# A change to a kernel

A Trainium2 kernel in raw Bass. Each change is traced through the code before it is run; then its result is given, and at the end why.

## The inputs

From the reference program:

~~~python
kernel_name = 'mk_flamingo_gated_d2_seqx_r4_1506d0'
~~~

The reference program's inputs, by name, type and shape:

~~~text
x: float32 [8, 256, 1024]
ctx_4096: float32 [8, 256, 1024]
g_xattn: float32 [2]
g_ffn: float32 [2]
L0_ffn_gate_w: float32 [16, 1024]
L0_ffn_u: float32 [1792, 1024]
L0_ffn_g: float32 [1792, 1024]
L0_ffn_d: float32 [1024, 1792]
L1_xattn_Wq: float32 [1024, 1024]
L1_xattn_bq: float32 [1024]
L1_xattn_Wk: float32 [1024, 1024]
L1_xattn_bk: float32 [1024]
L1_ffn_w_gate: float32 [512, 1024]
L1_ffn_s_wgate: float32 [512]
L1_ffn_w_up: float32 [512, 1024]
L1_ffn_s_wup: float32 [512]
L1_ffn_w_down: float32 [1024, 512]
L1_ffn_s_wdown: float32 [1024]
L1_ffn_inv_gate: float32 [1024]
L1_ffn_inv_up: float32 [1024]
L1_ffn_inv_inter: float32 [512]
~~~

## The kernel

This version passes the check below. Parts that the changes do not touch are left out, as marked.

~~~python
from contextlib import ExitStack, contextmanager
import numpy as np
import concourse.bass as bass
from concourse import mybir
from concourse.alu_op_type import AluOpType as ALU
F32 = mybir.dt.float32
F32R = mybir.dt.float32r
BF16 = mybir.dt.bfloat16
I32 = mybir.dt.int32
U32 = mybir.dt.uint32
ACT = mybir.ActivationFunctionType
AX_X = mybir.AxisListType.X
P = 128
B, L, D = 8, 256, 1024
TILES = B * L // P
KD = D // P
EPS = 1e-5
TOPK = int(2 * np.log(L))
LOWEST = -3.0e38
# ... lines 20 to 30 left out
def split_product(pe, out, a, b, first=True, last=True):
    pe.matmul(out, a[0], b[0], start=first, stop=False)
    pe.matmul(out, a[0], b[1], start=False, stop=False)
    return pe.matmul(out, a[1], b[0], start=False, stop=last)
def full_product(pe, out, a, b, first=True, last=True):
    return pe.matmul(out, a, b, start=first, stop=last)
def at_least(eng, sem, n):
    if not isinstance(n, int) or n > 0:
        eng.wait_ge(sem, n)
# ... lines 40 to 64 stand in the diff
        def sb(name, shape, dt=F32):
            return ctx_.enter_context(nc.sbuf_tensor("la_" + name, shape, dt))
        held = ctx_.enter_context(phase_semaphores(nc, reuse=True))
        def sem(name):
            return held("la_" + name)
        bank = [ctx_.enter_context(nc.psum_tensor(f"la_bank{i}", [P, 512], F32)) for i in range(8)]
        tab = sb("tab", [P, TABLE_COLS])
        v_raw = sb("v_raw", [P, 2, 2, C])
        q_n = sb("q_n", [P, 2, C])
        vs = sb("v_spec", [P, 2, 5, C])
        prod = sb("prod", [P, 4, C])
        cs = sb("cross", [P, 2, C])
        corr = sb("corr", [P, 4, L])
        wt = sb("wt", [P, 4, L])
        rest = sb("rest", [P, L])
        top = sb("top", [P, 4, 16])
        neg_max = sb("neg_max", [P, 4])
        spare = sb("spare", [P, 1])
        nextv = sb("nextv", [P, 8])
        wsum = sb("wsum", [P, 4])
        wrec = sb("wrec", [P, 4])
# ... lines 86 to 110 stand in the diff
        scales_after.signal_with(sem)
        x_in = sem("x_in")
        v_in = [sem(f"v_in{h}") for h in range(2)]
        block = ctx_.enter_context(nc.Block())
        U = 2 * B
        halfsl = lambda h: slice(h * C, (h + 1) * C)
        def steps(eng, step):
            def one(u, b, h):
                def on(off):
                    if isinstance(u, int) and not 0 <= u + off < U:
                        return None
                    return u + off, b + (h + off) // 2, (h + off) % 2
                step(on, b + 2 if h == 1 and not (isinstance(b, int) and b + 2 >= B) else None)
# ... lines 124 to 129 left out
                one(u, u // 2, u % 2)
        @block.sync
        def _(sp):
            def load_x(b):
                at_least(sp, x_in, 16 * b)
                sp.dma_start(X[:, bass.ds(2 * b, 2), :], x[bass.ds(b, 1)].rearrange("o (j p) d -> p (o j) d", p=P)).then_inc(x_in, 16)
            def load_v(u, b, h):
                at_least(sp, s["spec_v2"], u - 1)
                src = ctx[bass.ds(b, 1), :, h * C:(h + 1) * C].rearrange("o (j p) c -> p (o j) c", p=P)
# ... lines 139 to 147 stand in the diff
                sp.dma_start(produced[bass.ds(tile * P, P), :], zeros[:]).then_inc(s["filled"], 16)
            sp.wait_ge(s["zeroed"], 1)
            FEWEST = 2 * B * L // P
            with sp.Fori(1, B - 2) as b:
                for h in range(2):
                    load_v(2 * b + h, b, h)
                    fill(2 * b + (FEWEST - 2 + h))
                load_x(b + 2)
            sp.dma_start(Wk_home[:], Wk.rearrange("(k p) n -> p k n", p=P)).then_inc(s["Wk_in"], 16)
# ... lines 157 to 161 left out
            sp.wait_ge(s["filled"], 16 * (MAX_TILES - FEWEST))
            sp.wait_ge(s["Wk_in"], 16)
        @block.gpsimd
        def _(pool):
            pool.memset(ident[:], 1.0).then_inc(s["pchain"], 1)
            pool.wait_ge(s["pchain"], 1)
            pool.affine_select(out=ident[:], in_=ident[:], compare_op=ALU.is_equal, fill=0.0, base=0,
                               pattern=[[-1, P]], channel_multiplier=1).then_inc(s["consts"], 1)
            pool.memset(no_first[:], 1.0).then_inc(s["pchain"], 1)
            pool.wait_ge(s["pchain"], 2)
            pool.memset(no_first[0:1, :], 0.0).then_inc(s["consts"], 1)
            scales_after.prepare(pool)
# ... lines 174 to 179 stand in the diff
                pool.tensor_tensor(cs[:, 0, :], prod[:, 0, :], prod[:, 1, :], ALU.add).then_inc(s["sums"], 1)
                at_least(pool, s["prods"], 4 * u + 4)
                pool.tensor_tensor(cs[:, 1, :], prod[:, 2, :], prod[:, 3, :], ALU.subtract).then_inc(s["sums"], 1)
            def o_sum(u, i):
                at_least(pool, s["out_pe"], u)
                at_least(pool, s["oprods"], 8 * u + 2 * i + 2)
                a = 2 * (i % 2)
# ... lines 187 to 198 stand in the diff
                    norm.on_pool(pool, due)
            steps(pool, step)
        @block.scalar
        def _(act):
            act.wait_ge(s["gate_in"], 16)
            act.activation(tg[:], graw[:], ACT.Tanh).then_inc(s["tgd"], 1)
            act.wait_ge(s["consts"], 2)
            def normalise(u, b, h, j):
                at_least(act, s["spec_q"], u)
                tile = 2 * b + j
                xs = X[:, bass.ds(tile, 1), halfsl(h)]
                act.wait_ge(norm.ready, b + 1)
                scale, bias = norm.scale[:, bass.ds(tile, 1)], norm.shift[:, bass.ds(tile, 1)]
                act.activation(q_n[:, j, :], xs, ACT.Identity, scale=scale, bias=bias).then_inc(s["q_ready"], 1)
            def spectra(u, h, odd):
                if not odd:
                    at_least(act, s["spec_v1"], u + 1)
                    at_least(act, s["oprods"], 8 * (u - 1))
                    act.activation(vs[:, h, 0, :], bank[2][:], ACT.Copy)
                    act.activation(vs[:, h, 1, :], bank[2][:], ACT.Copy).then_inc(s["achain"], 1)
                    act.activation(vs[:, h, 2, :], bank[3][:], ACT.Copy, scale=no_first[:, 0:1])
                    at_least(act, s["achain"], u + 1)
                    act.activation(vs[0:1, h, 1, :], bank[3][0:1, :], ACT.Copy).then_inc(s["v_ev1"], 1)
                else:
                    at_least(act, s["spec_v2"], u + 1)
                    act.activation(vs[:, h, 3, :], bank[2][:], ACT.Copy)
# ... lines 225 to 259 stand in the diff
        @block.vector
        def _(dve):
            n = [0]
            def link(ins):
                n[0] += 1
                ins.then_inc(s["dchain"], 1)
# ... lines 266 to 271 stand in the diff
                at_least(dve, s["sums"], 2 * u)
                for i, (qk, vk) in enumerate(((0, 0), (1, 2), (1, 1), (0, 2))):
                    dve.tensor_tensor(prod[:, i, :], bank[qk][:], vs[:, h, vk, :], ALU.mult).then_inc(s["prods"], 1)
            def top_lags(u, between):
                def finish(c, part):
                    if c < 0:
                        return dve.memset(spare[:], 0.0)
# ... lines 279 to 314 stand in the diff
            def reached(name):
                at_least(dve, s[name], counted[name] + counted["base " + name])
            def o_products(u, h):
                at_least(dve, s["wspec"], u + 1)
                at_least(dve, s["v_ev2"], u + 1)
                pairs = (((0, 4), (2, 5)), ((2, 4), (1, 5)), ((3, 6), (4, 7)), ((4, 6), (3, 7)))
                for i, two in enumerate(pairs):
                    at_least(dve, s["osums"], 4 * u + (i - 1 if i >= 2 else 0))
                    for k, (vk, bk) in enumerate(two):
                        dve.tensor_tensor(oprod[:, 2 * (i % 2) + k, :], bank[bk][:], vs[:, h, vk, :],
# ... lines 325 to 334 stand in the diff
                top_lags(u, between)
                assert all(counted[name] == each for name, each in PER_UNIT.items()), counted
            def step(on, due):
                before, now, after = on(-1), on(0), on(1)
# ... lines 339 to 350 stand in the diff
                        at_least(dve, s["added"], before[0] + 1)
                        scales_after.variance(dve, X, before[1])
                        scales_after.tables(dve, before[1])
                if due is not None:
                    dve.wait_ge(x_in, 16 * (due + 1))
                    norm.variance(dve, X, due)
                    norm.tables(dve, due)
            dve.wait_ge(x_in, 16)
            norm.variance(dve, X, 0)
            norm.tables(dve, 0)
            steps(dve, step)
        @block.tensor
        def _(pe):
# ... lines 364 to 386 stand in the diff
                for c in range(4):
                    cols = slice(c * P, (c + 1) * P)
                    o = bank[2 + c // 2][:, (c % 2) * L:(c % 2 + 1) * L]
                    for i in range(2):
                        m = full_product(pe, o, cs[:, i, cols], lag_t(i), i == 0, i == 1)
# ... lines 392 to 415 stand in the diff
                if after:
# ... lines 417 to 427 stand in the diff
UP_COLS = 2 * INTER
MAX_TILES = 2 * B * L // P + EXPERTS
ROW_TILES = MAX_TILES + 2
class BatchScale:
    LINKS = 6
    def __init__(self, nc, ctx, tag):
        def sb(name, shape):
            return ctx.enter_context(nc.sbuf_tensor(f"{tag}_{name}", shape, F32))
# ... lines 436 to 439 left out
        self.var, self.root, self.power, self.step, self.now = (small[:, i, :] for i in range(5))
        self.scale, self.shift = (sb(n, [P, TILES]) for n in ("scale", "shift"))
# ... lines 442 to 446 left out
    def on_pool(self, pool, b):
        if isinstance(b, int) and b == 0:
# ... lines 449 to 451 left out
    def variance(self, dve, X, b):
        dve.memset(self.step, 0.0)
        for j in range(2):
            for g in range(2):
                x = X[:, bass.ds(2 * b + j, 1), g * 512:(g + 1) * 512].rearrange("p o d -> p (o d)")
                last = dve.bn_stats(self.stats[:, j, g, :], x)
        last.then_inc(self.chain, 1)
        dve.wait_ge(self.chain, self.LINKS * b + 1)
        dve.memset(self.step, 0.0)
        for j in range(2):
            last = dve.bn_aggr(self.mv[:, j, :], self.stats[:, j, :, :].rearrange("p a b -> p (a b)"))
        last.then_inc(self.chain, 1)
        dve.wait_ge(self.chain, self.LINKS * b + 2)
        dve.tensor_scalar(self.var, self.mv[:, :, 1], EPS, None, ALU.add).then_inc(self.var_ready, 1)
    def tables(self, dve, b):
        dve.wait_ge(self.root_ready, b + 1)
        dve.tensor_tensor(self.step, self.root, self.root, ALU.mult).then_inc(self.chain, 1)
        dve.wait_ge(self.chain, self.LINKS * b + 3)
        dve.tensor_tensor(self.step, self.step, self.var, ALU.mult).then_inc(self.chain, 1)
        dve.wait_ge(self.chain, self.LINKS * b + 4)
        dve.tensor_scalar(self.step, self.step, -0.5, 1.5, ALU.mult, ALU.add).then_inc(self.chain, 1)
        dve.wait_ge(self.chain, self.LINKS * b + 5)
        dve.tensor_tensor(self.now, self.root, self.step, ALU.mult).then_inc(self.chain, 1)
        dve.wait_ge(self.chain, self.LINKS * b + 6)
        dve.tensor_scalar(self.scale[:, bass.ds(2 * b, 2)], self.now, 1.0, None, ALU.mult)
        dve.scalar_tensor_tensor(out=self.shift[:, bass.ds(2 * b, 2)], in0=self.mv[:, :, 0], scalar=-1.0, in1=self.now,
                                 op0=ALU.mult, op1=ALU.mult).then_inc(self.ready, 1)
# ... lines 479 to 482 left out
def merged_product(pe, out, W, n):
    for k in range(KD):
        last = pe.matmul(out, W[1][:, k, (n // 2) * P:(n // 2 + 1) * P], W[0][:, k, (n % 2) * 512:(n % 2 + 1) * 512],
                         start=(k == 0), stop=(k == KD - 1))
    return last
def route(nc, gate_wT, X, norm, normal, token_of, token, place, slots, weights, first_tile, Wq, W, M32, bq, bk,
          shift, key_bias, constant):
    with ExitStack() as ctx:
        def sb(name, shape, dt=F32):
            return ctx.enter_context(nc.sbuf_tensor("rt_" + name, shape, dt))
        held = ctx.enter_context(phase_semaphores(nc))
# ... lines 494 to 496 left out
        bank = [ctx.enter_context(nc.psum_tensor(f"rt_bank{i}", [P, 512], F32)) for i in range(8)]
# ... lines 498 to 500 left out
        ident = sb("ident", [P, P])
        before = sb("before", [P, P])
# ... lines 503 to 510 left out
        both = sb("both", [P, TILES, EXPERTS])
        column_sum = sb("column_sum", [P, TILES, EXPERTS])
        rank = sb("rank", [P, TILES, EXPERTS])
        earlier = sb("earlier", [P, TILES + 1, EXPERTS])
# ... lines 515 to 543 left out
        def _(pool):
            pool.memset(ones[:], 1.0).then_inc(s["one"], 1)
            pool.wait_ge(s["one"], 1)
            pool.affine_select(out=ident[:], in_=ones[:], compare_op=ALU.is_equal, fill=0.0, base=0,
                               pattern=[[-1, P]], channel_multiplier=1).then_inc(s["consts"], 1)
            pool.affine_select(out=before[:], in_=ones[:], compare_op=ALU.is_gt, fill=0.0, base=0,
                               pattern=[[1, P]], channel_multiplier=-1).then_inc(s["consts"], 1)
            pool.iota(expert_i[:], pattern=[[1, EXPERTS]], base=0, channel_multiplier=0,
                      allow_small_or_imprecise_dtypes=True).then_inc(s["consts"], 1)
# ... lines 553 to 581 left out
        def _(dve):
            dve.memset(key_bias[:, :, 3].bitcast(F32), 0.0)
            dve.wait_ge(s["b_in"], 32)
            dve.tensor_tensor(bb[:], b_raw[:, 0, :], b_raw[:, 1, :], ALU.mult).then_inc(s["dot"], 1)
            dve.wait_ge(s["dot"], 1)
            dve.tensor_reduce(b_sum[:], bb[:], AX_X, ALU.add).then_inc(s["dot"], 1)
            def weigh(v, k):
                w, factor, total = W[v][:, k, :], b_raw[:, v, k:k + 1], by_bias[:, v, :]
                if k == 0:
                    made = dve.tensor_scalar(total, w, factor, None, ALU.mult)
                else:
                    dve.wait_ge(s["by_bias"], KD * v + k)
                    made = dve.scalar_tensor_tensor(out=total, in0=w, scalar=factor, in1=total, op0=ALU.mult, op1=ALU.add)
                made.then_inc(s["by_bias"], 1)
# ... lines 596 to 603 left out
            def link(ins):
                nonlocal n
                n += 1
                ins.then_inc(s["chain"], 1)
                dve.wait_ge(s["chain"], n)
            dve.wait_ge(s["logits"], TILES)
            link(dve.tensor_copy(logit[:].rearrange("p t e -> p (t e)"), bank[4][:, 0:TILES * EXPERTS]))
            for t in range(TILES):
                last = dve.max(top[:, t, :], logit[:, t, :])
            link(last)
            for t in range(TILES):
                last = dve.max_index(top_at[:, t, :], top[:, t, :], logit[:, t, :])
            dve.tensor_tensor(gap[:], top[:, :, 1], top[:, :, 0], ALU.subtract).then_inc(s["gap_ready"], 1)
            link(last)
            link(dve.tensor_copy(chosen[:], top_at[:, :, 0:2]))
            dve.wait_ge(s["consts"], 3)
            experts = expert_i[:, :].unsqueeze(1).broadcast_to([P, TILES, EXPERTS])
            for k in range(2):
                last = dve.tensor_tensor(is_k[k][:], experts, chosen[:, :, k].unsqueeze(2).broadcast_to([P, TILES, EXPERTS]),
                                         ALU.is_equal)
            link(last)
            dve.tensor_tensor(both[:], is_k[0][:], is_k[1][:], ALU.add).then_inc(s["chain"], 1)
# ... lines 626 to 654 left out
            dve.tensor_tensor(place[:], place[:], place_tile[:], ALU.add).then_inc(s["placed"], 1)
# ... lines 656 to 665 left out
        def _(pe):
            pe.wait_ge(s["consts"], 3)
# ... lines 668 to 671 left out
            def sums():
# ... lines 673 to 675 left out
                pe.matmul(bank[6][:, 0:TILES * EXPERTS], before[:], flat, start=True, stop=True).then_inc(s["sums_pe"], 1)
# ... lines 677 to 708 left out
def experts(nc, gate_up, down, normal, token_of, token, place, produced, first_tile, W, M32):
    with ExitStack() as ctx:
        held = ctx.enter_context(phase_semaphores(nc))
        def sb(name, shape, dt=F32):
            return ctx.enter_context(nc.sbuf_tensor("ex_" + name, shape, dt))
        def sem(name):
            return held("ex_" + name)
        bank = [ctx.enter_context(nc.psum_tensor(f"ex_bank{i}", [P, 512], F32)) for i in range(8)]
# ... lines 717 to 723 left out
        spare = sb("spare", [P, 1], I32)
# ... lines 725 to 730 left out
        ident = sb("ident", [P, P])
# ... lines 732 to 739 left out
        def _(sp):
# ... lines 741 to 749 left out
            for e in range(EXPERTS):
                lo, hi = bounds(sp, e)
                with sp.Fori(lo, hi) as g:
                    row = sp.snap(g * P)
                    sp.wait_ge(s["y_dve"], g + 2)
                    sp.dma_start(produced[bass.ds(row, P), :], y[:]).then_inc(s["y_st"], 16)
# ... lines 756 to 864 left out
def context_attention(nc, produced, slots, weights, ffn_gate, features, features_T, M32, M, shift, key_bias, constant, gate, X,
                      after):
    with ExitStack() as ctx:
        def sb(name, shape, dt=F32):
            return ctx.enter_context(nc.sbuf_tensor("xa_" + name, shape, dt))
# ... lines 870 to 874 left out
        bank = [ctx.enter_context(nc.psum_tensor(f"xa_bank{i}", [P, 512], F32)) for i in range(8)]
# ... lines 876 to 880 left out
        tg_ffn, tg, half_constant = gates[:, 0:1], gates[:, 1:2], gates[0:2, 2:3]
        row_gate = weights[:].rearrange("p t k -> p (t k)")
        small_u = sb("small_u", [P, 4], U32)
        at = [small_u[:, i:i + 1] for i in range(2)]
        spare, nought = (small_u[:, i:i + 1] for i in (2, 3))
# ... lines 886 to 893 left out
        ident = sb("ident", [P, P])
# ... lines 895 to 925 left out
        def _(pool):
# ... lines 927 to 931 left out
                pool.tensor_tensor(at[i % 2], slots[:].rearrange("p t k -> p (t k)")[:, bass.ds(n, 1)], nought, ALU.add).then_inc(s["at"], 1)
                pool.wait_ge(s["at"], 2 * n + 1)
                pool.tensor_tensor(spare, nought, nought, ALU.add).then_inc(s["at"], 1)
# ... lines 935 to 944 left out
            def merged_low(m):
                part = (slice(None), slice(None), slice(m * P, (m + 1) * P))
# ... lines 947 to 977 left out
        def _(act):
            for m in range(KD):
                part = (slice(None), slice(None), slice(m * P, (m + 1) * P))
# ... lines 981 to 1031 left out
        def _(dve):
# ... lines 1033 to 1043 left out
            def rows_low(b):
                for i in range(4):
                    dve.wait_ge(s["xT_hi"], 4 * b + i + 1)
                    part = (slice(None), slice(4 * (i % 2), 4 * (i % 2) + 4), slice((i // 2) * P, (i // 2 + 1) * P))
# ... lines 1048 to 1058 left out
            def step(b, before, now, more, two):
                if before:
                    dve.wait_ge(s["s_pe"], KD * b)
                    for j in range(2):
                        last = dve.tensor_reduce(row_max[:, j:j + 1], bank[4 + j][:, 0:L], AX_X, ALU.max)
# ... lines 1064 to 1106 left out
        def _(pe):
# ... lines 1108 to 1147 left out
            def outputs(b):
                pe.wait_ge(s["pT_out"], b + 1)
                pe.wait_ge(s["f_in"], 16 * (b + 1))
                for i in range(4):
# ... lines 1152 to 1154 left out
                    mm.then_inc(s["out_pe"], 1)
# ... lines 1156 to 1185 left out
def quantised_ffn(nc, w_gate_T, w_up_T, w_down_T, s_gate, s_up, s_down, inv_gate, inv_up, inv_inter, gate, X, norm, out):
    KH = HIDDEN // P
    with ExitStack() as ctx:
        def sb(name, shape, dt=F32):
            return ctx.enter_context(nc.sbuf_tensor("qf_" + name, shape, dt))
        held = ctx.enter_context(phase_semaphores(nc))
        def sem(name):
            return held("qf_" + name)
        bank = [ctx.enter_context(nc.psum_tensor(f"qf_bank{i}", [P, 512], F32)) for i in range(8)]
# ... lines 1195 to 1200 left out
        tg = sb("tg", [P, 1])
        ident = sb("ident", [P, P])
# ... lines 1203 to 1205 left out
        xs = [sb("xs_g", [P, D]), sb("xs_u", [P, D])]
# ... lines 1207 to 1239 left out
        def _(sp):
            sp.dma_start(tg[:], column(gate, 1)).then_inc(s["gate_in"], 16)
# ... lines 1242 to 1256 left out
            with sp.Fori(0, TILES) as t:
                sp.wait_ge(s["added"], t + 1)
                sp.dma_start(ov[bass.ds(t, 1)].rearrange("o p d -> p (o d)"), final[:]).then_inc(s["stored"], 16)
            sp.wait_ge(s["stored"], 16 * TILES)
        @block.gpsimd
        def _(pool):
            pool.memset(minus_magic[:], -MAGIC).then_inc(s["consts"], 1)
            pool.memset(plus_magic[:], MAGIC).then_inc(s["consts"], 1)
            pool.memset(ident[:], 1.0).then_inc(s["one"], 1)
            pool.wait_ge(s["one"], 1)
            pool.affine_select(out=ident[:], in_=ident[:], compare_op=ALU.is_equal, fill=0.0, base=0,
                               pattern=[[-1, P]], channel_multiplier=1).then_inc(s["consts"], 1)
            pool.wait_ge(vec_in[0], 16)
            pool.wait_ge(vec_in[1], 16)
            def step(on):
                a, m, e = on(2), on(0), on(-2)
                if a is not None:
                    for i, ready in enumerate(("xg_ready", "xu_ready")):
                        pool.wait_ge(s["xf_ready"], a + 1)
                        at_least(pool, s["magic_x"], 2 * (a - 1) + i + 1 if not (isinstance(a, int) and a == 0) else 0)
                        pool.tensor_tensor(xs[i][:], xf[:], smooth[i][:], ALU.mult).then_inc(s[ready], 1)
                if e is not None:
                    pool.wait_ge(s["y_ready"], 2 * e + 2)
                    at_least(pool, s["stored"], 16 * e)
                    pool.tensor_tensor(final[:], y[:], tile_of(X, e), ALU.add).then_inc(s["added"], 1)
                if m is not None:
# ... lines 1283 to 1286 left out
                    pool.tensor_tensor(hs[:], hidden_b[:], smooth_h[:], ALU.mult).then_inc(s["hs"], 1)
            pipeline(pool, step)
        @block.scalar
        def _(act):
            act.wait_ge(s["gate_in"], 16)
            act.activation(tg[:], tg[:], ACT.Tanh).then_inc(s["tg_done"], 1)
            act.wait_ge(s["consts"], 3)
# ... lines 1294 to 1296 left out
            def step(on):
# ... lines 1298 to 1303 left out
                if f is not None:
                    for i in range(2):
                        act.wait_ge(s["scale_ready"], f + 1)
                        at_least(act, s[("turned_g", "turned_u")[i]], f)
                        act.activation(xq[i][:], xs[i][:], ACT.Identity, scale=inv_x[:, i:i + 1], bias=plus_magic[:, 0:1]).then_inc(s["magic_x"], 1)
                if d is not None:
                    act.wait_ge(s["scale_h"], d + 1)
                    at_least(act, s["turned_h"], d)
                    act.activation(hq[:], hs[:], ACT.Identity, scale=inv_h[:, 0:1], bias=plus_magic[:, 0:1]).then_inc(s["magic_h"], 1)
# ... lines 1313 to 1315 left out
                if d is not None:
                    act.wait_ge(s["turned_h"], d + 1)
                    at_least(act, s["down_pe"], 2 * d)
                    act.activation(q_h[:].rearrange("p k t -> p (k t)"), bank[6][:], ACT.Identity, bias=minus_magic[:, 0:1]).then_inc(s["qh_ready"], 1)
                if f is not None:
                    for i in range(4):
                        act.wait_ge(s["turned_g"] if i < 2 else s["turned_u"], f + 1)
                        at_least(act, s["gate_pe"] if i < 2 else s["up_pe"], f)
                        act.activation(q[i // 2][:, 4 * (i % 2):4 * (i % 2) + 4, :].rearrange("p k t -> p (k t)"), bank[i][:],
                                       ACT.Identity, bias=minus_magic[:, 0:1]).then_inc(s["q_ready"], 1)
                if a is not None:
                    at_least(act, s["xg_ready"], a)
                    at_least(act, s["xu_ready"], a)
                    act.activation(xf[:], tile_of(X, a), ACT.Identity,
                                   scale=norm.scale[:, bass.ds(a, 1)], bias=norm.shift[:, bass.ds(a, 1)]).then_inc(s["xf_ready"], 1)
            pipeline(act, step)
        @block.vector
        def _(dve):
            def step(on):
# ... lines 1335 to 1338 left out
                if isinstance(e, int) and e == 0:
                    dve.wait_ge(vec_in[5], 16)
                    dve.wait_ge(s["tg_done"], 1)
                    dve.tensor_scalar(scale_d[:], scale_d[:], tg[:, 0:1], None, ALU.mult).then_inc(s["scale_d_ready"], 1)
                    dve.wait_ge(s["scale_d_ready"], 1)
                if e is not None:
                    for i in range(2):
                        dve.wait_ge(s["down_pe"], 2 * e + i + 1)
                        at_least(dve, s["added"], e)
                        dve.scalar_tensor_tensor(out=y[:, i * 512:(i + 1) * 512], in0=bank[7 - i][:], scalar=scale_h[:, bass.ds(e, 1)],
                                                 in1=scale_d[:, i * 512:(i + 1) * 512], op0=ALU.mult, op1=ALU.mult).then_inc(s["y_ready"], 1)
                if m is not None:
                    dve.wait_ge(s["gate_pe"], m + 1)
                    dve.scalar_tensor_tensor(out=gated[:], in0=bank[4][:], scalar=scale_x[:, bass.ds(m, 1), 0],
                                             in1=scale_w[0][:], op0=ALU.mult, op1=ALU.mult).then_inc(s["gated"], 1)
                if m is not None:
                    dve.wait_ge(s["up_pe"], m + 1)
                    dve.scalar_tensor_tensor(out=up[:], in0=bank[5][:], scalar=scale_x[:, bass.ds(m, 1), 1],
                                             in1=scale_w[1][:], op0=ALU.mult, op1=ALU.mult).then_inc(s["up"], 1)
                    dve.wait_ge(s["silu"], m + 1)
                    dve.wait_ge(s["up"], m + 1)
                    dve.tensor_tensor(bank[5][:], bank[4][:], up[:], ALU.mult).then_inc(s["hidden"], 1)
# ... lines 1361 to 1363 left out
                if a is not None:
                    for i, ready in enumerate(("xg_ready", "xu_ready")):
                        dve.wait_ge(s[ready], a + 1)
                        dve.tensor_reduce(peak[:, i:i + 1], xs[i][:], AX_X, ALU.max, apply_absolute_value=True).then_inc(s["chain"], 1)
                    dve.wait_ge(s["chain"], 3 * a + 2)
                    dve.tensor_scalar(scale_x[:, bass.ds(a, 1), :].rearrange("p o c -> p (o c)"), peak[:], 1.0 / QMAX, 1e-8, ALU.mult, ALU.max)
                    dve.tensor_scalar(scale_now[:], peak[:], 1.0 / QMAX, 1e-8, ALU.mult, ALU.max).then_inc(s["chain"], 1)
                    dve.wait_ge(s["chain"], 3 * a + 3)
                    dve.reciprocal(inv_x[:], scale_now[:]).then_inc(s["scale_ready"], 1)
                if m is not None:
# ... lines 1374 to 1377 left out
                    dve.tensor_scalar(scale_h_now[:], peak_h[:], 1.0 / QMAX, 1e-8, ALU.mult, ALU.max).then_inc(s["hchain"], 1)
                    dve.wait_ge(s["hchain"], 2 * m + 2)
                    dve.reciprocal(inv_h[:], scale_h_now[:]).then_inc(s["scale_h"], 1)
            pipeline(dve, step)
        @block.tensor
        def _(pe):
            pe.wait_ge(s["consts"], 3)
            def step(on):
# ... lines 1386 to 1390 left out
                if m is not None:
                    for i, (w, done) in enumerate(((w_g, "gate_pe"), (w_u, "up_pe"))):
                        pe.wait_ge(s["q_ready"], 4 * m + 2 * i + 2)
# ... lines 1394 to 1419 left out
def build(nc, x, ctx, ctx_T, g_xattn, g_ffn, router_T, gate_up, down, Wq, bq, Wk, bk, w_gate_T, w_up_T, w_down_T,
# ... lines 1421 to 1423 left out
    produced = nc.dram_tensor("produced", (MAX_TILES * P, D), F32, kind="Internal").ap()
    with ExitStack() as stack:
        def sb(name, shape, dt=F32):
            return stack.enter_context(nc.sbuf_tensor(name, shape, dt))
# ... lines 1428 to 1430 left out
        X = sb("X", [P, TILES, D])
        running = BatchScale(nc, stack, "running_ln")
        with ExitStack() as projection:
            def with_guest(name, guest):
                at = -(-nc.sbuf_base // 32) * 32
                owner = projection.enter_context(nc.sbuf_tensor(name, [P, KD, D], F32R))
                return owner, nc.alloc_sbuf_tensor_at(guest, [P, KD, D], F32, offset=at)
            M_hi, Wk_home = with_guest("M_hi", "Wk")
            lag_attention(nc, x, ctx, g_xattn, tables, Wk, Wk_home, X, running, produced)
# ... lines 1440 to 1443 left out
            with ExitStack() as lists:
                token = lists.enter_context(nc.sbuf_tensor("token", [P, TILES], I32))
                place = lists.enter_context(nc.sbuf_tensor("place", [P, TILES * 2], U32))
                W = [Wk_home, lists.enter_context(nc.sbuf_tensor("Wq", [P, KD, D], F32))]
                route(nc, router_T, X, running, normal, token_of, token, place, slots, weights, first_tile, Wq, W, M32, bq, bk,
                      shift, key_bias, constant)
                experts(nc, gate_up, down, normal, token_of, token, place, produced, first_tile, W, M32)
            context_attention(nc, produced, slots, weights, g_ffn, ctx, ctx_T, M32, [M_hi, M_lo], shift, key_bias, constant, g_xattn, X, running)
        quantised_ffn(nc, w_gate_T, w_up_T, w_down_T, s_gate, s_up, s_down, inv_gate, inv_up, inv_inter, g_ffn, X, running, out)
def kernel(**inputs):
    import concourse.bacc as bacc
    from concourse.bass_utils import run_bass_kernel_spmd
    nc = bacc.Bacc("TRN2", target_bir_lowering=False, num_devices=1)
    def by_expert(w):
        return w.reshape(EXPERTS, INTER, KD, P).transpose(0, 3, 2, 1)
    def columns(v):
# ... lines 1460 to 1466 stand in the diff
        "Wq": a["L1_xattn_Wq"], "bq": columns(a["L1_xattn_bq"]), "Wk": a["L1_xattn_Wk"], "bk": columns(a["L1_xattn_bk"]),
        "w_gate_T": a["L1_ffn_w_gate"].T, "w_up_T": a["L1_ffn_w_up"].T, "w_down_T": a["L1_ffn_w_down"].T,
        "s_gate": a["L1_ffn_s_wgate"], "s_up": a["L1_ffn_s_wup"], "s_down": a["L1_ffn_s_wdown"],
        "inv_gate": a["L1_ffn_inv_gate"], "inv_up": a["L1_ffn_inv_up"], "inv_inter": a["L1_ffn_inv_inter"],
        "tables": fourier_tables(),
    }
    arrays, args = {}, []
    for name, array in laid_out.items():
        arrays["in_" + name] = np.ascontiguousarray(array)
        args.append(nc.dram_tensor("in_" + name, arrays["in_" + name].shape, mybir.dt.from_np(array.dtype), kind="ExternalInput").ap())
# ... lines 1477 to 1480 stand in the diff
~~~

## The check

Each version is built for the chip and then run in the instruction-level simulator with its race detector on. The run must end, and the outputs must be finite and agree with the reference within bounds. A version can fail by a data race, a semaphore race, a deadlock, NaN or inf, wrong values, a read of memory that it has not written, or a refusal by the build. The simulator fills memory that was never written with NaN and refuses most reads of bytes that still belong to an earlier tile.

## Change 1, to the kernel above

~~~diff
--- before.py
+++ after.py
@@ -40,25 +40,39 @@
 def column(vector, i):
     return vector[i:i + 1].rearrange("(a b) -> a b", a=1).partition_broadcast(P).rearrange("p a b -> p (a b)")
 def fourier_tables():
-    t = np.arange(L)[:, None].astype(np.float64)
+    w = np.pi / L
+    p = np.arange(P)[:, None].astype(np.float64)
     k = np.arange(P)[None, :].astype(np.float64)
-    even, odd = 2 * np.pi * t * k / L, np.pi * t * (2 * k + 1) / L
-    alternate = (-1.0) ** np.arange(L)
-    seq = np.stack([np.cos(even), np.sin(even), np.cos(odd), np.sin(odd)], 1)
-    inverse = seq.copy() * 2.0
-    seq[:, 1, 0] = alternate
-    inverse[:, 0, 0] = 1.0
-    inverse[:, 1, 0] = alternate
-    ext = seq.copy()
-    ext[L - 1, 0, 0] += L
-    ext[L - 1, 2:] -= seq[:, 2:].sum(0)
-    lag = inverse[:, :2] / L
-    pos = inverse / (2 * L)
-    pos[:, 1, 0] *= -1.0
-    seq, ext = (x.reshape(2, P, 4, P).transpose(1, 0, 2, 3).reshape(P, -1) for x in (seq, ext))
-    lag, pos = (x.transpose(2, 1, 0).reshape(P, -1) for x in (lag, pos))
-    return np.concatenate([seq, ext, lag, pos], 1).astype(np.float32)
-TABLE_COLS = 2 * 4 * P * 2 + 2 * L + 4 * L
+    sign = (-1.0) ** np.arange(P)
+    def kinds(at):
+        return np.stack([np.cos(2 * k * w * at), np.sin(2 * k * w * at), np.cos((2 * k + 1) * w * at), np.sin((2 * k + 1) * w * at)], 1)
+    middle = p - (L - 1) / 2
+    rows = kinds(middle)
+    rows[:, 1, 0] = np.sin(np.pi * middle[:, 0])
+    last = np.zeros((3, P, P))
+    last[0, 0, 0] = L
+    last[1, 0] = -2 * rows[:, 2].sum(0)
+    last[2, 0] = sign
+    lags = kinds(p)
+    lags[:, 1, 0] = 0
+    lags[0, 1, 0] = 1
+    lags[0, 3] = -sign
+    found = np.concatenate([P + np.arange(P), (P - np.arange(P)) % P])[None, :]
+    angle = 2 * np.pi * p * found / L
+    lag = np.stack([2 * np.cos(angle), 2 * np.sin(angle)], 0) / L
+    lag[0, 0] = 1 / L
+    lag[1, 0] = (-1.0) ** found[0] / L
+    pos = kinds(p + 0.5).transpose(1, 2, 0) * 2
+    pos[0, 0] = 1
+    pos[1, 0] = -np.sin(np.pi * (p[:, 0] + 0.5))
+    pos /= 2 * L
+    parts = [rows.reshape(P, -1), *last, lags.reshape(P, -1), lag.transpose(1, 0, 2).reshape(P, -1),
+             pos.transpose(1, 0, 2).reshape(P, -1), sign[:, None] * (k == 0)]
+    return np.concatenate(parts, 1).astype(np.float32)
+ROWS_AT, LAST_AT, LAGS_AT, LAG_AT, POS_AT, SIGN_AT = 0, 4 * P, 7 * P, 11 * P, 11 * P + 2 * L, 15 * P + 2 * L
+TABLE_COLS = SIGN_AT + P
+def mirrored(x):
+    return np.concatenate([x[:, :P], x[:, P:][:, ::-1]], 1)
 def lag_attention(nc, x, ctx, gate, tables, Wk, Wk_home, X, scales_after, produced):
     C = 512
     with ExitStack() as ctx_:
@@ -86,25 +100,32 @@
         wT = sb("wT", [P, 2, C])
         oprod = sb("oprod", [P, 4, C])
         osum = sb("osum", [P, 4, C])
+        v_less = sb("v_less", [P, 2, C])
+        q_less = sb("q_less", [P, C])
+        w_less = sb("w_less", [P, 4, P])
         tg = sb("tg", [P, 1])
+        less_tg = sb("less_tg", [P, 1])
         graw = sb("graw", [P, 1])
         no_first = sb("no_first", [P, 1])
         zeros = sb("zeros", [P, D])
         ident = sb("ident", [P, P])
         def table(kind_off, n):
             return tab[:, kind_off:kind_off + n]
-        def seq_t(blk, kind):
-            return table((blk * 4 + kind) * P, P)
-        def ext_t(blk, kind):
-            return table(8 * P + (blk * 4 + kind) * P, P)
+        def rows_t(kind):
+            return table(ROWS_AT + kind * P, P)
+        def last_t(kind):
+            return tab[0:1, LAST_AT + kind * P:LAST_AT + (kind + 1) * P]
+        def lags_t(kind):
+            return table(LAGS_AT + kind * P, P)
         def lag_t(kind):
-            return table(16 * P + kind * L, L)
-        def pos_t(kind, j):
-            return table(16 * P + 2 * L + kind * L + j * P, P)
-        names = """tab_in gate_in Wk_in zeroed filled consts added dchain
+            return table(LAG_AT + kind * L, L)
+        def pos_t(kind):
+            return table(POS_AT + kind * P, P)
+        sign_t = table(SIGN_AT, P)
+        names = """tab_in tab_rest gate_in Wk_in zeroed filled consts added dchain
                    q_ready spec_q spec_v1 spec_v2 v_ev1 v_ev2 prods sums
                    corr_pe corr_sb maxed exed wdone wdone2 wtr wt_ready wspec
-                   oprods osums out_pe top_chain pchain achain tgd""".split()
+                   oprods osums out_pe top_chain pchain achain tgd v_fold q_fold w_fold wrec plus half_added""".split()
         s = {n: sem(n) for n in names}
         norm = BatchScale(nc, ctx_, "first_ln")
         norm.signal_with(sem)
@@ -139,9 +160,10 @@
                 sp.dma_start(v_raw[:, h, :, :], src).then_inc(v_in[h], 16)
             load_x(0)
             load_v(0, 0, 0)
-            sp.dma_start(tab[:], tables).then_inc(s["tab_in"], 16)
+            sp.dma_start(tab[:, 0:LAGS_AT], tables[:, 0:LAGS_AT]).then_inc(s["tab_in"], 16)
             sp.dma_start(graw[:], column(gate, 0)).then_inc(s["gate_in"], 16)
             load_v(1, 0, 1)
+            sp.dma_start(tab[:, LAGS_AT:], tables[:, LAGS_AT:]).then_inc(s["tab_rest"], 16)
             load_x(1)
             load_x(2)
             def fill(tile):
@@ -174,6 +196,21 @@
             norm.prepare(pool)
             norm.on_pool(pool, 0)
             pool.memset(zeros[:], 0.0).then_inc(s["zeroed"], 1)
+            def v_halves(u, b, h):
+                pool.wait_ge(v_in[h], 16 * (b + 1))
+                pool.tensor_tensor(v_less[:, h, :], v_raw[:, h, 0, :], v_raw[:, h, 1, :], ALU.subtract).then_inc(s["v_fold"], 1)
+                pool.tensor_tensor(v_raw[:, h, 0, :], v_raw[:, h, 0, :], v_raw[:, h, 1, :], ALU.add).then_inc(s["v_fold"], 1)
+            def q_halves(u):
+                pool.wait_ge(s["q_ready"], 2 * u + 2)
+                pool.tensor_tensor(q_less[:], q_n[:, 0, :], q_n[:, 1, :], ALU.subtract).then_inc(s["q_fold"], 1)
+                pool.tensor_tensor(q_n[:, 0, :], q_n[:, 0, :], q_n[:, 1, :], ALU.add).then_inc(s["q_fold"], 1)
+            def w_halves(u, g):
+                pool.wait_ge(s["wdone"], 4 * u + 2 * g + 2)
+                two = slice(2 * g, 2 * g + 2)
+                a, b = wt[:, two, 1:P], wt[:, two, P + 1:L]
+                pool.tensor_tensor(w_less[:, two, 1:P], a, b, ALU.subtract).then_inc(s["w_fold"], 1)
+                pool.tensor_copy(w_less[:, two, 0:1], wt[:, two, P:P + 1]).then_inc(s["w_fold"], 1)
+                pool.tensor_tensor(a, a, b, ALU.add).then_inc(s["w_fold"], 1)
             def c_sums(u):
                 at_least(pool, s["prods"], 4 * u + 2)
                 at_least(pool, s["corr_pe"], 2 * u)
@@ -187,12 +224,19 @@
                 pool.tensor_tensor(osum[:, i, :], oprod[:, a, :], oprod[:, a + 1, :],
                                    ALU.add if i % 2 == 0 else ALU.subtract).then_inc(s["osums"], 1)
             def step(on, due):
-                before, after = on(-1), on(1)
+                before, now, after, next2 = on(-1), on(0), on(1), on(2)
+                if next2:
+                    v_halves(*next2)
                 if before:
                     for i in range(4):
                         o_sum(before[0], i)
                 if after:
                     c_sums(after[0])
+                if now:
+                    w_halves(now[0], 0)
+                    w_halves(now[0], 1)
+                if next2:
+                    q_halves(next2[0])
                 if before and before[2] == 1:
                     scales_after.on_pool(pool, before[1])
                 if due is not None:
@@ -225,35 +269,46 @@
                     act.activation(vs[:, h, 4, :], bank[3][:], ACT.Copy).then_inc(s["v_ev2"], 1)
             def lags_out(u, g):
                 at_least(act, s["corr_pe"], 2 * u + g + 1)
-                at_least(act, s["wdone2"], 4 * u)
+                at_least(act, s["wdone2"], 4 * (u - 1) + 2 * g + 2)
                 act.activation(corr[:, 2 * g:2 * g + 2, :].rearrange("p a l -> p (a l)"), bank[2 + g][:],
                                ACT.Copy).then_inc(s["corr_sb"], 1)
             def exponent(u, c):
                 at_least(act, s["maxed"], 4 * u + c + 1)
                 at_least(act, s["wtr"], u)
                 act.activation(wt[:, c, :], corr[:, c, :], ACT.Exp, bias=neg_max[:, c:c + 1]).then_inc(s["exed"], 1)
+            def share(u, c):
+                act.wait_ge(s["wrec"], 4 * u + c + 1)
+                act.activation(wt[:, c, :], wt[:, c, :], ACT.Identity, scale=wrec[:, c:c + 1]).then_inc(s["wdone"], 1)
             def weights_out(u):
                 for j in range(2):
                     at_least(act, s["wtr"], u + 1)
                     at_least(act, s["wspec"], u)
                     act.activation(wT[:, j, :], bank[6 + j][:], ACT.Copy).then_inc(s["wt_ready"], 1)
             def step(on, due):
-                before, now, after, next2 = on(-1), on(0), on(1), on(2)
+                now, after, next2 = on(0), on(1), on(2)
                 if now:
-                    lags_out(now[0], 0)
-                    lags_out(now[0], 1)
                     exponent(now[0], 0)
                     exponent(now[0], 1)
                 if after:
                     spectra(after[0], after[2], False)
                 if now:
-                    exponent(now[0], 2)
-                    exponent(now[0], 3)
+                    share(now[0], 0)
                 if after:
                     spectra(after[0], after[2], True)
                 if next2:
                     for j in range(2):
                         normalise(*next2, j)
+                if now:
+                    exponent(now[0], 2)
+                    share(now[0], 1)
+                    exponent(now[0], 3)
+                    share(now[0], 2)
+                if after:
+                    lags_out(after[0], 0)
+                if now:
+                    share(now[0], 3)
+                if after:
+                    lags_out(after[0], 1)
                 if now:
                     weights_out(now[0])
             steps(act, step)
@@ -266,6 +321,7 @@
                 dve.wait_ge(s["dchain"], n[0])
             link(dve.memset(nextv[:], LOWEST))
             dve.wait_ge(s["tgd"], 1)
+            link(dve.tensor_scalar(less_tg[:], tg[:], -1.0, None, ALU.mult))
             def c_products(u, h):
                 at_least(dve, s["spec_q"], u + 1)
                 at_least(dve, s["v_ev1"], u + 1)
@@ -279,36 +335,33 @@
                     w = wt[:, c, :]
                     if part == 0:
                         at_least(dve, s["exed"], 4 * u + c + 1)
-                        return dve.scalar_tensor_tensor(out=w, in0=rest[:], scalar=LOWEST, in1=w, op0=ALU.is_equal,
-                                                        op1=ALU.mult, accum_out=wsum[:, c:c + 1])
-                    if part == 1:
-                        return dve.reciprocal(wrec[:, c:c + 1], wsum[:, c:c + 1])
-                    return dve.tensor_scalar(w, w, wrec[:, c:c + 1], None, ALU.mult)
+                        count("top_chain", dve.scalar_tensor_tensor(out=w, in0=rest[:], scalar=LOWEST, in1=w, op0=ALU.is_equal,
+                                                                    op1=ALU.mult, accum_out=wsum[:, c:c + 1]))
+                    else:
+                        dve.reciprocal(wrec[:, c:c + 1], wsum[:, c:c + 1]).then_inc(s["wrec"], 1)
                 for c in range(4):
                     if c == 2:
                         between()
                     at_least(dve, s["corr_sb"], 2 * u + c // 2 + 1)
-                    count("top_chain", finish(c - 1, 0))
+                    finish(c - 1, 0)
                     count("top_chain", dve.max(top[:, c, 0:8], corr[:, c, :]))
                     reached("top_chain")
                     dve.tensor_scalar(neg_max[:, c:c + 1], top[:, c, 0:1], -1.0, None, ALU.mult).then_inc(s["maxed"], 1)
                     count("top_chain", dve.match_replace(rest[:], top[:, c, 0:8], corr[:, c, :], LOWEST))
                     reached("top_chain")
-                    count("top_chain", finish(c - 1, 1))
+                    finish(c - 1, 1)
                     count("top_chain", dve.max(top[:, c, 8:16], rest[:]))
                     reached("top_chain")
                     count("top_chain", dve.tensor_copy(nextv[:, 0:TOPK - 8], top[:, c, 8:TOPK]))
                     reached("top_chain")
-                    count("wdone", finish(c - 1, 2))
+                    dve.memset(spare[:], 0.0)
                     count("wdone2", dve.match_replace(rest[:], nextv[:], rest[:], LOWEST))
                     reached("wdone2")
-                count("top_chain", finish(3, 0))
+                finish(3, 0)
                 reached("top_chain")
-                count("top_chain", finish(3, 1))
-                reached("top_chain")
-                count("wdone", finish(3, 2))
+                finish(3, 1)
             counted = {}
-            PER_UNIT = {"top_chain": 26, "wdone2": 4, "wdone": 5}
+            PER_UNIT = {"top_chain": 20, "wdone2": 4}
             def count(name, ins):
                 counted[name] = counted.get(name, 0) + 1
                 ins.then_inc(s[name], 1)
@@ -325,10 +378,16 @@
                                           ALU.mult).then_inc(s["oprods"], 1)
             def add(u, b, h):
                 at_least(dve, s["out_pe"], u + 1)
-                for j in range(2):
-                    xs = X[:, bass.ds(2 * b + j, 1), halfsl(h)]
-                    i = dve.scalar_tensor_tensor(out=xs, in0=bank[4 + j][:].rearrange("p (a c) -> p a c", a=1), scalar=tg[:, 0:1], in1=xs, op0=ALU.mult, op1=ALU.add)
-                i.then_inc(s["added"], 1)
+                for i, signs in enumerate(((tg, tg), (tg, less_tg))):
+                    if i:
+                        at_least(dve, s["half_added"], 2 * u + 2)
+                    for j in range(2):
+                        xs = X[:, bass.ds(2 * b + j, 1), halfsl(h)]
+                        made = dve.scalar_tensor_tensor(out=xs, in0=bank[4 + i][:].rearrange("p (a c) -> p a c", a=1), scalar=signs[j][:, 0:1],
+                                                        in1=xs, op0=ALU.mult, op1=ALU.add)
+                        if i == 0:
+                            made.then_inc(s["half_added"], 1)
+                made.then_inc(s["added"], 1)
             def lags(u, between):
                 for name, each in PER_UNIT.items():
                     counted[name], counted["base " + name] = 0, u * each
@@ -339,12 +398,12 @@
                 def output_spectra():
                     if before:
                         o_products(before[0], before[2])
+                    if after:
+                        c_products(after[0], after[2])
                 if now:
                     lags(now[0], output_spectra)
                 else:
                     output_spectra()
-                if after:
-                    c_products(after[0], after[2])
                 if before:
                     add(*before)
                     if before[2] == 1:
@@ -364,23 +423,20 @@
             pe.wait_ge(s["tab_in"], 16)
             pe.wait_ge(s["consts"], 1)
             def spectra(u, b, h):
-                pe.wait_ge(v_in[h], 16 * (b + 1))
+                more, less, last = v_raw[:, h, 0, :], v_less[:, h, :], v_raw[0:1, h, 1, :]
+                at_least(pe, s["v_fold"], 2 * u + 2)
                 at_least(pe, s["corr_sb"], 2 * u)
-                for i in range(2):
-                    for j in range(2):
-                        m = full_product(pe, bank[2 + i][:], ext_t(j, i), v_raw[:, h, j, :], j == 0, j == 1)
-                m.then_inc(s["spec_v1"], 1)
-                at_least(pe, s["q_ready"], 2 * u + 2)
+                full_product(pe, bank[2][:], rows_t(0), more, True, False)
+                full_product(pe, bank[2][:], last_t(0), last, False, True)
+                full_product(pe, bank[3][:], rows_t(1), less).then_inc(s["spec_v1"], 1)
+                at_least(pe, s["q_fold"], 2 * u + 2)
                 at_least(pe, s["prods"], 4 * u)
-                for i in range(2):
-                    for j in range(2):
-                        m = full_product(pe, bank[i][:], seq_t(j, i), q_n[:, j, :], j == 0, j == 1)
-                m.then_inc(s["spec_q"], 1)
+                full_product(pe, bank[0][:], rows_t(0), q_n[:, 0, :])
+                full_product(pe, bank[1][:], rows_t(1), q_less[:]).then_inc(s["spec_q"], 1)
                 at_least(pe, s["v_ev1"], u + 1)
-                for i in range(2):
-                    for j in range(2):
-                        m = full_product(pe, bank[2 + i][:], ext_t(j, 2 + i), v_raw[:, h, j, :], j == 0, j == 1)
-                m.then_inc(s["spec_v2"], 1)
+                full_product(pe, bank[2][:], rows_t(2), more, True, False)
+                full_product(pe, bank[2][:], last_t(1), last, False, True)
+                full_product(pe, bank[3][:], rows_t(3), less).then_inc(s["spec_v2"], 1)
             def correlate(u):
                 at_least(pe, s["sums"], 2 * u + 2)
                 at_least(pe, s["v_ev2"], u + 1)
@@ -392,24 +448,26 @@
                     if c % 2:
                         m.then_inc(s["corr_pe"], 1)
             def turn_weights(u):
-                at_least(pe, s["wdone"], 5 * u + 5)
+                at_least(pe, s["w_fold"], 6 * u + 6)
                 at_least(pe, s["oprods"], 8 * u)
                 for j in range(2):
                     for c in range(4):
-                        m = pe.transpose(bank[6 + j][:, c * P:(c + 1) * P], wt[:, c, j * P:(j + 1) * P], ident[:])
+                        m = pe.transpose(bank[6 + j][:, c * P:(c + 1) * P], wt[:, c, 0:P] if j == 0 else w_less[:, c, :], ident[:])
                 m.then_inc(s["wtr"], 1)
             def weight_spectra(u):
+                more, less, first = wT[:, 0, :], wT[:, 1, :], wT[0:1, 1, :]
                 at_least(pe, s["wt_ready"], 2 * u + 2)
                 at_least(pe, s["added"], u)
-                for i in range(4):
-                    for j in range(2):
-                        m = full_product(pe, bank[4 + i][:], seq_t(j, i), wT[:, j, :], j == 0, j == 1)
-                m.then_inc(s["wspec"], 1)
+                full_product(pe, bank[4][:], lags_t(0), more, True, False)
+                full_product(pe, bank[4][:], last_t(2), first, False, True)
+                full_product(pe, bank[5][:], lags_t(1), less, True, False)
+                full_product(pe, bank[5][:], sign_t, more, False, True)
+                full_product(pe, bank[6][:], lags_t(2), more)
+                full_product(pe, bank[7][:], lags_t(3), less).then_inc(s["wspec"], 1)
             def positions(u):
-                at_least(pe, s["osums"], 4 * u + 4)
-                for j in range(2):
-                    for i in range(4):
-                        m = full_product(pe, bank[4 + j][:], pos_t(i, j), osum[:, i, :], i == 0, i == 3)
+                for i, (j, first) in enumerate(((0, True), (1, True), (1, False), (0, False))):
+                    at_least(pe, s["osums"], 4 * u + i + 1)
+                    m = full_product(pe, bank[4 + j][:], pos_t(i), osum[:, i, :], first, not first)
                 m.then_inc(s["out_pe"], 1)
             def step(on, due):
                 before, now, after = on(-1), on(0), on(1)
@@ -417,11 +475,12 @@
                     spectra(*after)
                 if before:
                     positions(before[0])
+                if after:
+                    if isinstance(after[0], int) and after[0] == 0:
+                        pe.wait_ge(s["tab_rest"], 16)
+                    correlate(after[0])
                 if now:
                     turn_weights(now[0])
-                if after:
-                    correlate(after[0])
-                if now:
                     weight_spectra(now[0])
             steps(pe, step)
 EXPERTS, INTER = 16, 112
@@ -1460,7 +1519,7 @@
         return v.reshape(KD, P).T
     a = {name: np.asarray(value) for name, value in inputs.items()}
     laid_out = {
-        "x": a["x"], "ctx": a["ctx_4096"], "ctx_T": a["ctx_4096"].transpose(0, 2, 1),
+        "x": mirrored(a["x"]), "ctx": mirrored(a["ctx_4096"]), "ctx_T": mirrored(a["ctx_4096"]).transpose(0, 2, 1),
         "g_xattn": a["g_xattn"], "g_ffn": a["g_ffn"], "router_T": a["L0_ffn_gate_w"].T,
         "gate_up": np.concatenate([by_expert(a["L0_ffn_g"]), by_expert(a["L0_ffn_u"])], -1).reshape(EXPERTS, P, KD * UP_COLS),
         "down": a["L0_ffn_d"].reshape(D, EXPERTS, INTER).transpose(1, 2, 0),
@@ -1477,4 +1536,4 @@
     args.append(nc.dram_tensor("result", OUTPUT, F32, kind="ExternalOutput").ap())
     build(nc, *args)
     result = run_bass_kernel_spmd(nc, [arrays], core_ids=[0])
-    return result.results[0]["result"]
+    return mirrored(result.results[0]["result"])
~~~

### Trace

1. Hunks in order.
 - Host tables: new layout ROWS_AT 0, LAST_AT 512, LAGS_AT 896, LAG_AT 1408, POS_AT 1920, SIGN_AT 2432; `TABLE_COLS` goes from 3584 to 2560.
 - Tiles `v_less`, `q_less`, `w_less`, `less_tg`; semaphores `tab_rest`, `v_fold`, `q_fold`, `w_fold`, `wrec`, `plus`, `half_added`.
 - SP: the table arrives in two DMAs.
 - Pool: `v_halves`, `q_halves`, `w_halves`, and a new step order.
 - ACT: `lags_out` moves to `after` with a new `wdone2` wait; `share` takes over the scaling.
 - DVE: `finish` is cut, `c_products` moves into `between`, `add` becomes four instructions.
 - PE: `spectra`, `weight_spectra` and `positions` use fewer products, `positions` waits per matmul, and `correlate` moves up.
 - Host: inputs and result are mirrored.

2. Table and space. The parts are 4P + 3P + 4P + 2L + 4P + P = 2560 columns, equal to `TABLE_COLS`. Space per partition: minus 4096 bytes for the table, plus 4096 + 2048 + 2048 for the three halves, so about 4 KiB of growth; the total cannot be formed from the printed lines. `rows_t` and `last_t` end at 896, covered by `tab_in`. Later columns are first read in `correlate(0)`, behind `pe.wait_ge(s["tab_rest"], 16)`.

3. Are the v halves ordered? `v_halves` waits `v_in[h]` at 16(b+1), and PE waits `v_fold` 2u+2. The next load of that h waits `spec_v2` at u-1, which is unit u-2's last read of both `v_raw` and `v_less`. For u=2 this is 1, unit 0. Closed. In the in-place add, each Pool core reads and writes only its own partitions.

4. Are the q halves ordered? `normalise(u)` waits `spec_q` u, `q_halves(u)` waits `q_ready` 2u+2, PE waits `q_fold` 2u+2. Unit 0 is made at step -2 and used at step -1. `q_less` is rewritten only after `spec_q` reached u, through `q_ready`.

5. Weights. `share(u,c)` increments `wdone`, 4 per unit; `w_halves` waits 4u+2 and 4u+4; three increments for each of two groups give `w_fold` 6u+6. The next `exponent` waits `wtr`, so both `wt` and `w_less` are free by then. `w_less` columns 0 and 1:P are all written before the transpose.

6. DVE counts. `top_chain` per unit: four each of max, match_replace, second max and tensor_copy make 16, and `finish(0..3, 0)` makes 4, so 20. `wdone2` is 4. Both agree with `PER_UNIT`. `wsum` is written by a counted instruction and a `reached("top_chain")` stands before the reciprocal. `spare` memsets are each followed by a counted instruction and its wait before the next one.

7. `corr`. `lags_out(u,g)` waits `wdone2` 4(u-1)+2g+2. For u=1: g=0 waits 2 and g=1 waits 4, after DVE has read lags c=0,1 and c=2,3. ACT's own `exponent` reads come earlier in its FIFO, with `share(1)` and `share(3)` waiting on reciprocals that followed those exponentials. The same-engine read of `corr` by `exponent` waits `maxed`, itself behind DVE's wait on `corr_sb`. Ordered.

8. Deadlock, middle step n. DVE stops in `between` after c=1. `o_products(n-1)` needs `wspec` n from step n-1; `c_products(n+1)` needs `v_ev1`, which ACT makes before `share(n,0)`. `exponent(n,2)` comes after `spectra` and `normalise(n+2)`, which need PE `spectra(n+1)` only; its inputs were folded in step n-1. `lags_out(n+1,0)` needs `correlate(n+1)`, which needs `positions(n-1)` and `c_sums(n+1)`, neither needing `share(n,3)`. Pool's `w_halves` follows both sums. No cycle appears.

9. `add`. Bank 4 is used twice with `tg`, each incrementing `half_added`, so 2u+2 is right; then bank 5 with `tg` and `less_tg`. The second update of X reads finished values. `weight_spectra(u)` still waits `added` u before overwriting banks 4 and 5.

10. `positions` formerly waited `osums` 4u+4. Its first matmul now waits only 4u+1 and does `start=True` into bank[4]. Does DVE still read bank 4 at that point? The pairs are `((0, 4), (2, 5))`, then `((2, 4), (1, 5))`, so pair i=1, k=0 reads bank 4. DVE waits only `osums` 4u for pairs 0 and 1. `o_sum(u,0)` waits `oprods` 8u+2, which covers pair 0 alone; the bank 4 read of pair 1 is increment 8u+3.

11. Does another wait cover it? In a middle step, `spectra(n+1)` stands ahead of `positions(n-1)` on PE and waits `v_ev1` n+2. ACT made that after `at_least(act, s["oprods"], 8 * (u - 1))` with u=n+1, hence 8n, all of unit n-1's products. For n=1 this is 8, all of unit 0. So step 10's suspicion is closed for middle steps.

12. The tail, U=16. At n=15, `on(1)` gives None, so no `spectra` runs on PE. `positions(14)` is then guarded only by `osums` 57. The chain is `osums` 57, Pool, `oprods` 114; the bank 4 read of pair 1 is `oprods` 115. The last earlier PE cover reached `oprods` 112. `o_products(14)` itself waits for `wspec` 15, so it cannot have been finished by an earlier PE wait. At n=16 the same holds: `osums` 61 covers `oprods` 122, while the read is 123. Nothing orders the PE write of bank 4 after the DVE read. The Trainium skill's PSUM page says a TensorE write and a VectorE read in one bank and quadrant need a semaphore between them, since the hardware does not arbitrate. Pool's add may be long enough to hide it, but that is time, not order.

13. The remaining matmuls. i=1 into bank 5 waits `osums` 4u+2, behind `oprods` 8u+4, covering both bank 5 reads. i=2 and i=3 follow. `last_t` and `last`/`first` operands are both one partition starting at 0, a legal K=1. Interleaved groups are in separate banks. The algebra of the mirrored tables has consistent shapes; its values are not fully worked out here.

14. Weighing. Counts, folds and queue order close. What remains is the early start of `positions` in the last two units, where the incidental cover through `v_ev1` vanishes. A detector that follows semaphores should report bank 4, PE write against DVE read. Values would probably be right in simulated time, so the race would be met first; the risk to this forecast is a detector that looks only at overlap in time.

Verdict before the run: it fails with a data race (chance of passing: 35 in 100).

### Result

The version failed with a data race.

~~~text
PsumBankConflict: PSUM bank conflict (core 0): PE WRITE(la_bank4) and the earlier DVE READ(la_bank4) both use PSUM bank 4, partitions 0-31, and nothing orders them: the earlier instruction is DVE instruction #1050 and engine PE is only synchronized with DVE instructions through #1049.
Prior Instruction I-2050 : DVE TensorTensor wait:S[la_osums]>=56 out=[dt.float32@la_oprod_set+1024:[[2048, 128], [1, 512]]] in=[dt.float32@la_bank4_set:[[512, 128], [1, 512]], dt.float32@la_v_spec_set+1024:[[5120, 128], [1, 512]]] op=AluOpType.mult  update:S[la_oprods]++1
Current Instruction I-2568 :  PE Matmult wait:S[la_osums]>=57 out=[dt.float32@la_bank4_set:[[512, 128], [1, 512]]] in=[dt.float32@la_osum_set:[[2048, 128], [1, 512]], dt.float32@la_tab_set+1920:[[2560, 128], [1, 128]]] start_tensor_calc=True stop_tensor_calc=False tile_size=(128, 128) tile_position=(0, 0) 
~~~

## Trying a fix

Steps 10 and 12 found it. The message's PE wait `la_osums` >= 57 is unit 14's 4u+1. The unordered DVE instruction #1050 is pair 1's `la_bank4` read, `oprods` 115. PE's first matmul must wait for `osums` 4u+2, which covers `oprods` 116; the other waits suffice.

~~~diff
--- before.py
+++ after.py
@@ -467,5 +467,5 @@
             def positions(u):
                 for i, (j, first) in enumerate(((0, True), (1, True), (1, False), (0, False))):
-                    at_least(pe, s["osums"], 4 * u + i + 1)
+                    at_least(pe, s["osums"], 4 * u + max(i, 1) + 1)
                     m = full_product(pe, bank[4 + j][:], pos_t(i), osum[:, i, :], first, not first)
                 m.then_inc(s["out_pe"], 1)
~~~

The first matmul now waits for Pool's second sum, itself behind `oprods` 8u+4, so both DVE reads of `bank[4]` precede the write in units 14 and 15 too. The second matmul already needed that count, so no cycle or new count arises, and no space is added. Earlier units ran before the report. What remains is a fault in the tail or later phases, and the values of the mirrored tables, whose phases and signs look consistent. Chance of passing: 86 in 100.

The patched version passed the check.

The passing check confirms that `osums` 4u+2 closes the reported race and that no second fault followed; the patched version was not run on a chip. It is a cure. It gives up the first matmul's start after the first sum alone; the other per-matmul waits stay. One correction: "must wait for `osums` 4u+2" is too strong, since a direct wait for `oprods` 8u+3 would also cover the read.

## Why change 1 failed

The deciding rule is in the Trainium skill's PSUM page: a TensorE write and a VectorE read of one bank and quadrant need semaphore order, since the hardware does not arbitrate. Before the change, `positions` waited for `osums` 4u+4, behind `oprods` 8u+8 and so behind every product.

On a chip an overlap would raise a collision and corrupt data. Pool's 512-column add, beside that product, likely leaves room to avoid it; not run.

The trace in hindsight. One premise of step 8 is false: it says that ACT's `spectra` and `normalise(n+2)` need PE `spectra(n+1)` only. ACT's `spectra(n+1)` also waits for `oprods` 8n, as step 11 says, and `normalise(n+2)` also waits for `norm.ready`. Step 8's conclusion stands, since DVE makes those products in `between`, before it needs `exponent(n,2)`, and raises the `norm.ready` count that is needed no later than step n-1.

Steps 10 to 12 decided the case, and they hold. The doubt in step 14, whether the detector looks only at overlap in time, is settled: it reports missing order. The closures in steps 3 to 9 and 13, and the table algebra that step 13 left unworked, are supported by the patched version passing with those lines unchanged. The remark that values would probably be right is a guess, not run.

To carry over. When one wait before a group of matmuls is split into a wait per matmul, check for each first write to a PSUM bank that its own count, or another wait that stands before it on the same engine, covers every earlier access by another engine to that bank in the same quadrants. Check it again in the last steps, where waits belonging to the next unit drop out.
